# A change to a kernel

A Trainium2 kernel in Tile for eight cores. Each change is traced through the code before it is run; then its result is given, and at the end why.

## The inputs

From the reference program:

~~~python
kernel_name = 'mk_flamingo_gated_d1_seqx_r2_c312c7'
~~~

The reference program's inputs, by name, type and shape, before any split over the cores:

~~~text
x: bfloat16 [16, 224, 512]
ctx_1024: bfloat16 [16, 750, 512]
g_xattn: bfloat16 [1]
g_ffn: bfloat16 [1]
L0_xattn_Wq: bfloat16 [512, 512]
L0_xattn_Wk: bfloat16 [512, 512]
L0_xattn_Wv: bfloat16 [512, 512]
L0_xattn_Wo: bfloat16 [512, 512]
L0_ffn_w1: bfloat16 [8, 512, 2048]
L0_ffn_b1: bfloat16 [8, 2048]
L0_ffn_w2: bfloat16 [8, 2048, 512]
L0_ffn_b2: bfloat16 [8, 512]
~~~

## The kernel

This version passes the check below.

~~~python
import contextlib
import concourse.bass as bass
import concourse.tile as tile
from concourse import mybir
from concourse.masks import make_identity
from concourse.replica_groups import get_cc_xor_peer_info
BF = mybir.dt.bfloat16
F32 = mybir.dt.float32
AF = mybir.ActivationFunctionType
OP = mybir.AluOpType
ET = mybir.EngineType
D, H, DH, FF = 512, 16, 32, 2048
NB, T, S = 2, 224, 750
NT = 2
M = (128, 96)
KC, NKC = 125, 6
CYC = 0.5128
def input_shard_spec():
    e = ("core_a", "core_b", "hbm")
    return {
        "x": (e, None, None),
        "ctx_1024": (e, None, None),
        "L0_ffn_w1": (e, None, None),
        "L0_ffn_b1": (e, None),
        "L0_ffn_w2": (e, None, None),
        "L0_ffn_b2": (e, None),
    }
F0DMA = True
LOADS = "c0 wk0 x00 wk1 x01 c1 wq wv c3 cl x10 x11 wo b1 ga g b"
BEFORE = {}
ORDER = """
warm ident k000 ld_a00 st_a00 k010 ke000 k030 rs_a00 ke010 ld_a01 st_a01 k020 ke030 xn_a00 k011 rs_a01 ke020 tp_a00
xn_a01 ke011 k021 te_a00 tp_a01 ke021 k001 te_a01 k031 ke001 q00 ke031 q02 qe00 s000:348 qe02 q01 sig0001 v01 qe01
sig0000 s001 ve01 v03 sig0010 sig0011 q03 ve03 s002 qe03 ld_a10 v00 sig0020 cl st_a10 ld_a11 sig0021 s010 st_a11
rs_a10 v13 sig0101 ve00 rs_a11 sig0100 s011 xn_a10 v15 sig0110 xn_a11 te_a10 ve13 te_a11 ld0 sig0111 s012 b1e ve15
k131 sig0120 k110 ke131 sig0121 s020 ke110 tg k111 sig0201 b2t ld1 q10 sig0200 ke111 s021 qe10 v05 sig0211 sig0210
s022 ve05 k101 sig0220 ld2 q11 sig0221 ke101 s030 qe11 v02 sig0300 sig0301 s031 ve02 v04 sig0310 ld3 sig0311 k100 ve04
s032 ke100 pv00 sig0321 pv01 sig0320 pve00 s100 pve01 pv02 sig1000 pv03 sig1001 pve02 s101 pve03 k120 sig1010 q12
sig1011 ke120 s102 qe12 o00 sig1020 sig1021 s110 oe00 o01 sig1101 st_f00 sig1100 v14 oe01 rs_f00 s111 ve14 v10 sig1111
st_f01 sig1110 k121 ve10 rs_f01 s112 xn_f00 v11 sig1120 xn_f01 x1b00 te_f00 ke121 te_f01 sig1121 s120 ve11 v12 enter
sig1200 x1b01 sig1201 k130 ve12 s121 ke130 q13 sig1211 f02 qe13 sig1210 s122 fe02 f05 sig1221 sig1220 f04 fe05 s130
fe04 f00 sig1300 sig1301 f07 fe00 s131 fe07 f01 sig1310 sig1311 f03 fe01 s132 fe03 pv12 sig1320 pv10 sig1321 pve12
pv11 pve10 ge1 pv13 pve11 ge2 f06 pve13 ge0 o10 fe06 o11 oe10 ge3 st_f10 yB0 yB1 oe11 rs_f10 yB2 yB3 st_f11 yA0 yeB
rs_f11 yA1 xn_f10 sendB xn_f11 x1b10 tp_f10 yA2 te_f10 x1b11 tp_f11 yA3 te_f11 f16 yeA sendA f11 fe16 f13 fe11 f12
fe13 f14 fe12 f17 fe14 f10 fe17 f15 fe10 yE0 fe15 yE1 yE2 yE3 yG0 yeE yG1 sendE yG2 yG3 yF0 yeG yF1 sendG yF2 yF3 yC0
yeF yC1 yC2 sendF yC3 yD0 yeC yD1 yD2 yD3 yeD sendC sendD
"""
class Plan:
    def __init__(self):
        self.emit = {}
    def add(self, name, eng, dur, emit, **scheduling):
        self.emit[name] = emit
def kernel(tc: tile.TileContext, ins: dict, outs: list) -> None:
    nc = tc.nc
    out = outs[0]
    x_in, ctx_in = ins["x"], ins["ctx_1024"]
    wq, wk, wv, wo = (ins["L0_xattn_W" + c] for c in "qkvo")
    w1_in, b1_in, w2_in, b2_in = (ins["L0_ffn_" + c] for c in ("w1", "b1", "w2", "b2"))
    ctx_rows = ctx_in.rearrange("b s d -> (b s) d")
    st = contextlib.ExitStack()
    with st:
        sb = st.enter_context(tc.sbuf_pool(name="sb", bufs=1))
        rot = st.enter_context(tc.sbuf_pool(name="rot", bufs=2))
        pp = st.enter_context(tc.sbuf_pool(name="pp", bufs=4))
        gen = st.enter_context(tc.psum_pool(name="gen", bufs=2))
        scp = st.enter_context(tc.psum_pool(name="scp", bufs=3))
        ident = sb.tile([128, 128], BF, name="ident")
        warm = sb.tile([128, 192], BF, name="warm")
        wkT = sb.tile([128, 4, 512], BF, name="wkT")
        wqT = sb.tile([128, 4, 512], BF, name="wqT")
        wvT = sb.tile([128, 4, 512], BF, name="wvT")
        woT = sb.tile([128, 4, 512], BF, name="woT")
        ctxT = sb.tile([128, 4, 1504], BF, name="ctxT")
        ctxL = sb.tile([128, 4, 16], BF, name="ctxL")
        xs = [sb.tile([128, NT, D], BF, name=f"xs{b}") for b in range(NB)]
        w1 = sb.tile([128, 4, FF], BF, name="w1")
        w2 = sb.tile([128, 16, D], BF, name="w2")
        b1r = sb.tile([128, 16], BF, name="b1r")
        b1c = sb.tile([128, 16], F32, name="b1c")
        b2b = sb.tile([128, D], BF, name="b2b")
        b2t = sb.tile([128, D], F32, name="b2t")
        gb = sb.tile([128, 2], BF, name="gb")
        tg = sb.tile([128, 2], F32, name="tg")
        mhalf = sb.tile([128, 2], F32, name="mhalf")
        scr = sb.tile([128, 2], F32, name="scr")
        kT = sb.tile([128, 4, 1500], BF, name="kT")
        V = sb.tile([128, 12, D], BF, name="V")
        qT = [sb.tile([128, 4, T], BF, name=f"qT{b}") for b in range(NB)]
        xnT = [sb.tile([128, 4, T], BF, name=f"xnT{b}") for b in range(NB)]
        x2T = xnT
        oT = [sb.tile([128, 4, T], BF, name=f"oT{b}") for b in range(NB)]
        x1 = [[sb.tile([128, D], F32, name=f"x1_{b}{t}") for t in range(NT)] for b in range(NB)]
        pre = sb.tile([128, 16, T], F32, name="pre", tag="preh")
        hT = [sb.tile([128, 16, T], BF, name="hT0"), None]
        groups = {"f": 1, "h": 2, "q": 4}
        pieces = [("A", 0, "f", 0, 512), ("B", 0, "h", 0, 256), ("C", 0, "q", 0, 128),
                  ("D", 1, "q", 0, 128), ("E", 1, "f", 0, 256), ("F", 1, "f", 256, 512), ("G", 1, "h", 0, 256)]
        first_tok = {"f": 0, "h": 128, "q": 192}
        wide = [sb.tile([128, 8, D], BF, name="wide0"), None]
        half = [sb.tile([128, 8, 256], BF, name=f"half{i}") for i in range(2)]
        narrow = [sb.tile([96, 8, D], BF, name=f"narrow{b}") for b in range(NB)]
        def landing(piece):
            key, b, grp, lo, hi = piece
            if grp != "f":
                return narrow[b][0:64, :, :] if grp == "h" else narrow[b][64:96, :, :]
            return wide[0][:] if b == 0 else half[lo // 256][:]
        mm = nc.tensor.matmul
        P = Plan()
        live = {}
        tr = nc.sync.dma_start_transpose
        def xload(b, t):
            nc.sync.dma_start(out=xs[b][:M[t], t, :], in_=x_in[b, 128 * t:128 * t + M[t], :])
        def ctx(lo, hi):
            return lambda: tr(out=ctxT[:, :, lo:hi], in_=ctx_rows[lo:hi, :])
        def weight(to, src, lo=0, hi=D):
            return lambda: tr(out=to[:, :, lo:hi], in_=src[lo:hi, :])
        loads = dict(
            c0=(448, ctx(0, 448)), c1=(304, ctx(448, 752)), c3=(736, ctx(752, 1488)),
            wk0=(256, weight(wkT, wk, 0, 256)), wk1=(256, weight(wkT, wk, 256, 512)),
            wq=(512, weight(wqT, wq)), wv=(512, weight(wvT, wv)), wo=(512, weight(woT, wo)),
            cl=(16, lambda: tr(out=ctxL[:], in_=ctx_rows[1484:1500, :])),
            x00=(-128, lambda: xload(0, 0)), x01=(-96, lambda: xload(0, 1)), x10=(-128, lambda: xload(1, 0)), x11=(-96, lambda: xload(1, 1)),
            ga=(-20, lambda: nc.sync.dma_start(out=gb[:, 0:1], in_=ins["g_xattn"][:].unsqueeze(0).to_broadcast([128, 1]))),
            g=(-20, lambda: nc.sync.dma_start(out=gb[:, 1:2], in_=ins["g_ffn"][:].unsqueeze(0).to_broadcast([128, 1]))),
            b1=(16, lambda: tr(out=b1r[:], in_=b1_in[:, :].rearrange("a (c p) -> (a c) p", p=128))),
            b=(-128, lambda: nc.sync.dma_start(out=b2b[:], in_=b2_in[:, :].to_broadcast([128, D]))))
        arrive, end, was = {}, 1000, None
        for name in LOADS.split():
            rows, start = loads[name]
            start()
            end += {(1, 1): 280, (0, 1): 190, (1, 0): 105, (0, 0): 190}.get((was, rows > 0), 245)
            end += 3.5 * rows if rows > 0 else -2.85 * rows
            was = int(rows > 0)
            end += 700 if name == "cl" else 0
            arrive[name] = end + 950
        w1v = w1_in[0].rearrange("(c p) f -> p c f", p=128)
        w2v = w2_in[0].rearrange("(c p) d -> p c d", p=128)
        nc.vector.memset(warm[:], 0.0)
        nc.vector.memset(mhalf[:], -0.5)
        nc.scalar.activation(scr[:], mhalf[:], AF.Sigmoid)
        make_identity(nc, ident[:])
        def filler(w):
            cols = live.pop("fill", 0)
            while cols > 32:
                n = min(cols, 192)
                mm(w[:, 0:n], lhsT=warm[:, 0:128], rhs=warm[:, 0:n], start=True, stop=True)
                cols -= n
        def psum(key, shape, dt=F32):
            t = gen.tile(shape, dt, name="g_" + key, tag="gen")
            live[key] = t
            if dt is F32 and len(shape) == 2 and shape[1] == 512:
                filler(t)
            live.pop("fill", 0)
            return t
        def warmup():
            w = psum("warm", [128, 512])
            for _ in range(24):
                mm(w[:, 0:192], lhsT=warm[:, 0:128], rhs=warm[:], start=True, stop=True)
        P.add("warm", "PE", 4200, warmup, prio=0, take={"gen": 1}, give={"gen": 1}, at=600)
        small = {}
        def ln(tag, src, b, t, deps, prio):
            m = M[t]
            def stats():
                s6 = rot.tile([m, 6], F32, name="s6_" + tag, tag="s6")
                mv = sb.tile([m, 2], F32, name="mv_" + tag)
                ve = sb.tile([m, 1], F32, name="ve_" + tag)
                small[tag] = dict(mv=mv, ve=ve)
                nc.vector.bn_stats(out=s6[:], in_=src())
                nc.vector.bn_aggr(out=mv[:], in_=s6[:])
                nc.vector.tensor_scalar(out=ve[:], in0=mv[:, 1:2], scalar1=1e-5, scalar2=None, op0=OP.add)
            P.add("st_" + tag, "DVE", 1000, stats, deps=deps, prio=prio)
            def rstd():
                r = sb.tile([m, 1], F32, name="rs_" + tag)
                small[tag]["rs"] = r
                nc.gpsimd.tensor_tensor(out=r[:], in0=small[tag]["ve"][:], in1=mhalf[:m, 0:1], op=OP.pow)
            P.add("rs_" + tag, "POOL", 505, rstd, deps=["st_" + tag], prio=prio)
            def norm():
                xn = rot.tile([m, D], BF, name="xn_" + tag, tag="xn")
                small[tag]["xn"] = xn
                nc.vector.tensor_scalar(out=xn[:], in0=src(), scalar1=small[tag]["mv"][:, 0:1],
                                        scalar2=small[tag]["rs"][:], op0=OP.subtract, op1=OP.mult)
            P.add("xn_" + tag, "DVE", 456, norm, deps=["rs_" + tag], prio=prio)
        def transposes(tag, dst, t, prio, by_dma):
            m, cols = M[t], slice(128 * t, 128 * t + M[t])
            if by_dma:
                P.add("te_" + tag, "SP", 100, lambda: nc.sync.dma_start_transpose(out=dst[:, :, cols], in_=small[tag]["xn"][:]),
                      deps=["xn_" + tag], prio=prio, lat=2900)
                return
            def pe():
                p = psum("T" + tag, [128, 4, m], BF)
                for k in range(4):
                    nc.tensor.transpose(p[:, k, :], small[tag]["xn"][:, k * 128:(k + 1) * 128], ident[:m, :m])
            P.add("tp_" + tag, "PE", 260, pe, deps=["xn_" + tag, "ident"], prio=prio, take={"gen": 1}, lat=200)
            def ev():
                nc.vector.tensor_copy(out=dst[:, :, cols], in_=live["T" + tag][:])
            P.add("te_" + tag, "DVE", 310, ev, deps=["tp_" + tag], prio=prio, give={"gen": 1})
        P.add("ident", "POOL", 10, lambda: None, prio=0, at=700)
        for n, (wt, wv_, lo) in enumerate(((w1, w1v, 0), (w1, w1v, 1), (w2, w2v, 0), (w2, w2v, 1))):
            def wload(n=n, wt=wt, wv_=wv_, lo=lo):
                cut = (slice(None), slice(None), slice(lo * 1024, lo * 1024 + 1024)) if n < 2 else (slice(None), slice(lo * 8, lo * 8 + 8))
                nc.sync.dma_start(out=wt[cut], in_=wv_[cut])
            P.add(f"ld{n}", "SP", 3180, wload, deps=[], after=["te_a11"] if n == 0 else [f"ld{n - 1}"], lat=2000)
        def gate():
            nc.scalar.activation(tg[:], gb[:], AF.Tanh)
        P.add("tg", "ACT", 300, gate, prio=3, at=arrive["g"])
        P.add("b1e", "DVE", 120, lambda: nc.vector.tensor_copy(out=b1c[:], in_=b1r[:]), prio=1, at=arrive["b1"])
        P.add("b2t", "POOL", 1534, lambda: nc.gpsimd.tensor_scalar(out=b2t[:], in0=b2b[:], scalar1=tg[:, 1:2], scalar2=None, op0=OP.mult),
              deps=["tg"], prio=3, at=arrive["b"])
        P.add("cl", "DVE", 120, lambda: nc.vector.tensor_copy(out=ctxT[:, :, 1488:1500], in_=ctxL[:, :, 4:16]), prio=2, at=arrive["cl"])
        for b in range(NB):
            for t in range(NT):
                tag = f"a{b}{t}"
                src = (lambda b=b, t=t: xs[b][:M[t], t, :])
                dep_at = arrive[f"x{b}{t}"]
                P.add(f"ld_{tag}", "POOL", 1, lambda: None, prio=0, at=dep_at, lat=0)
                ln(tag, src, b, t, [f"ld_{tag}"], 1 if b == 0 else 3)
                transposes(tag, xnT[b], t, 1 if b == 0 else 3.2, b == 1)
            for g in range(4):
                def qpe(b=b, g=g):
                    p = psum(f"q{b}{g}", [128, 512])
                    for k in range(4):
                        mm(p[:, 0:T], lhsT=wqT[:, k, g * 128:(g + 1) * 128], rhs=xnT[b][:, k, :], start=k == 0, stop=k == 3)
                def qev(b=b, g=g):
                    nc.vector.tensor_copy(out=qT[b][:, g, :], in_=live[f"q{b}{g}"][:, 0:T])
                P.add(f"q{b}{g}", "PE", 4 * T * CYC, qpe, deps=[f"te_a{b}{t}" for t in range(NT)],
                      prio=(1.5 if b == 0 else 4.0) + g * 0.2, at=arrive["wq"], take={"gen": 1}, lat=200)
                P.add(f"qe{b}{g}", "DVE", 298, qev, deps=[f"q{b}{g}"], prio=1.5, give={"gen": 1})
                for hf in range(2):
                    lo, hi = ((0, 448), (448, 750)) if b == 0 else ((750, 1125), (1125, 1500))
                    lo, hi = (lo, hi)[hf] if isinstance(lo, tuple) else (lo, hi)
                    early = b == 0
                    def kpe(b=b, g=g, hf=hf, lo=lo, hi=hi, early=early):
                        if early:
                            p = scp.tile([128, 2, 512], F32, name=f"k{b}{g}{hf}", tag="sc")[:, 0, :]
                            filler(p)
                            p = p[:, 0:hi - lo]
                            live[f"k{b}{g}{hf}"] = p
                        else:
                            p = psum(f"k{b}{g}{hf}", [128, hi - lo])
                        for k in range(4):
                            mm(p, lhsT=wkT[:, k, g * 128:(g + 1) * 128], rhs=ctxT[:, k, lo:hi], start=k == 0, stop=k == 3)
                    def kev(b=b, g=g, hf=hf, lo=lo, hi=hi, early=early):
                        src = live[f"k{b}{g}{hf}"]
                        if early:
                            nc.scalar.copy(out=kT[:, g, lo:hi], in_=src)
                        else:
                            nc.vector.tensor_copy(out=kT[:, g, lo:hi], in_=src[:])
                    at = max(arrive["wk0" if g < 2 else "wk1"], arrive[("c0", "c1")[hf] if b == 0 else ("c3", "cl")[hf]])
                    slots = {"sc": 2} if early else {"gen": 1}
                    P.add(f"k{b}{g}{hf}", "PE", 4 * (hi - lo) * (CYC if b or hf else 0.43), kpe, deps=["cl"] if b and hf else [],
                          prio=(1.6 if b == 0 else 4.0) + g * 0.2, at=at, take=slots, lat=200)
                    P.add(f"ke{b}{g}{hf}", "ACT" if early else "DVE", 370 if early else 455, kev, deps=[f"k{b}{g}{hf}"], prio=1.6 if b == 0 else 3, give=slots)
            for c in range(NKC):
                lo = b * S + c * KC
                def vpe(b=b, c=c, lo=lo):
                    p = psum(f"v{b}{c}", [128, D])
                    for k in range(4):
                        mm(p[:KC, :], lhsT=ctxT[:, k, lo:lo + KC], rhs=wvT[:, k, :], start=k == 0, stop=k == 3)
                def vev(b=b, c=c):
                    nc.vector.tensor_copy(out=V[:KC, b * NKC + c, :], in_=live[f"v{b}{c}"][:KC, :])
                P.add(f"v{b}{c}", "PE", 4 * D * CYC, vpe, deps=["cl"] if b else [], prio=2.9 if b == 0 else 4.9,
                      at=max(arrive["wv"], arrive["c1" if b == 0 else "c3"]), take={"gen": 1}, lat=200)
                P.add(f"ve{b}{c}", "DVE", 598, vev, deps=[f"v{b}{c}"], prio=3, give={"gen": 1})
        for b in range(NB):
            for g in range(4):
                for dc in range(3):
                    first = dc == 0
                    def spe(b=b, g=g, dc=dc, first=first):
                        if first:
                            live[f"pt{b}{g}"] = pp.tile([128, 4, NKC, T], BF, name=f"pt{b}{g}", tag="pt")
                        tl = [scp.tile([128, 2, 512], F32, name=f"s{b}{g}{dc}{i}", tag="sc") for i in range(2)]
                        live[f"s{b}{g}{dc}"] = tl
                        for j in range(2):
                            lo = b * S + (dc * 2 + j) * KC
                            for q in range(4):
                                mm(tl[q // 2][:KC, q % 2, j * T:(j + 1) * T],
                                   lhsT=kT[32 * q:32 * q + 32, g, lo:lo + KC], rhs=qT[b][32 * q:32 * q + 32, g, :],
                                   start=True, stop=True, tile_position=(32 * q, 0))
                    deps = [f"qe{b}{g}", f"ke{b}{g}0"] + ([f"ke{b}{g}1"] if dc else [])
                    if b == 0 and dc == 0:
                        deps = [f"qe{b}{g}", f"ke{b}{g}0"]
                    P.add(f"s{b}{g}{dc}", "PE", 230, spe, deps=deps, prio=0.0, lat=200,
                          take={"sc": 4, **({"pt": 1} if first else {})}, mode="row",
                          after=[live["prev_s"]] if "prev_s" in live else [])
                    live["prev_s"] = f"s{b}{g}{dc}"
                    for i in range(2):
                        def sig(b=b, g=g, dc=dc, i=i):
                            nc.scalar.activation(live[f"pt{b}{g}"][:KC, 2 * i:2 * i + 2, 2 * dc:2 * dc + 2, :].rearrange("p h c q -> p h (c q)"),
                                                 live[f"s{b}{g}{dc}"][i][:KC, :, 0:2 * T], AF.Sigmoid, scale=DH ** -0.5)
                        P.add(f"sig{b}{g}{dc}{i}", "ACT", 798, sig, deps=[f"s{b}{g}{dc}"], prio=5 + b, give={"sc": 2})
                def pv(b=b, g=g):
                    p = psum(f"pv{b}{g}", [128, T])
                    for c in range(NKC):
                        for q in range(4):
                            hd = (4 * g + q) * DH
                            mm(p[32 * q:32 * q + 32, :], lhsT=V[:KC, b * NKC + c, hd:hd + DH],
                               rhs=live[f"pt{b}{g}"][:KC, q, c, :], start=c == 0, stop=c == NKC - 1, tile_position=(0, 32 * q))
                def pve(b=b, g=g):
                    nc.vector.tensor_copy(out=oT[b][:, g, :], in_=live[f"pv{b}{g}"][:])
                nxt = 4 * b + g + 1
                P.add(f"pv{b}{g}", "PE", 690, pv, deps=[f"sig{b}{g}{dc}{i}" for dc in range(3) for i in range(2)] + [f"ve{b}{c}" for c in range(NKC)],
                      prio=-1, after=[f"s{nxt // 4}{nxt % 4}1"] if nxt < 8 else [], take={"gen": 1}, give={"pt": 1}, mode="col", lat=200)
                P.add(f"pve{b}{g}", "DVE", 298, pve, deps=[f"pv{b}{g}"], prio=1, give={"gen": 1})
            for t in range(NT):
                m = M[t]
                def ope(b=b, t=t, m=m):
                    p = psum(f"o{b}{t}", [128, D])
                    for g in range(4):
                        mm(p[:m, :], lhsT=oT[b][:, g, 128 * t:128 * t + m], rhs=woT[:, g, :], start=g == 0, stop=g == 3)
                def oev(b=b, t=t, m=m):
                    nc.vector.scalar_tensor_tensor(out=x1[b][t][:m, :], in0=live[f"o{b}{t}"][:m, :], scalar=tg[:m, 0:1],
                                                   in1=xs[b][:m, t, :], op0=OP.mult, op1=OP.add)
                P.add(f"o{b}{t}", "PE", 4 * D * CYC, ope, deps=[f"pve{b}{g}" for g in range(4)] + ["tg"], prio=1.0,
                      at=arrive["wo"], take={"gen": 1}, lat=200)
                P.add(f"oe{b}{t}", "DVE", 663, oev, deps=[f"o{b}{t}"], prio=0.5, give={"gen": 1})
                tag = f"f{b}{t}"
                ln(tag, (lambda b=b, t=t, m=m: x1[b][t][:m, :]), b, t, [f"oe{b}{t}"], 0.6)
                transposes(tag, x2T[b], t, 0.8, F0DMA and b == 0)
                P.add(f"x1b{b}{t}", "POOL", 1217, lambda b=b, t=t, m=m: nc.gpsimd.tensor_tensor(
                    out=x1[b][t][:m, :], in0=x1[b][t][:m, :], in1=b2t[:m, :], op=OP.add), deps=[f"xn_{tag}", "b2t"], prio=5)
            for fp in range(8):
                def f1(b=b, fp=fp):
                    p = psum(f"f{b}{fp}", [128, 2, T])
                    for j in range(2):
                        f = 2 * fp + j
                        for k in range(4):
                            mm(p[:, j, :], lhsT=w1[:, k, f * 128:(f + 1) * 128], rhs=x2T[b][:, k, :], start=k == 0, stop=k == 3)
                P.add(f"f{b}{fp}", "PE", 8 * T * CYC, f1, deps=[f"te_f{b}{t}" for t in range(NT)] + ["ld0" if fp < 4 else "ld1"], prio=5.0 + b + 0.01 * fp, take={"gen": 1}, lat=200)
                if b == 0:
                    def fe(b=b, fp=fp):
                        for j in range(2):
                            f = 2 * fp + j
                            nc.vector.tensor_scalar(out=pre[:, f, :], in0=live[f"f{b}{fp}"][:, j, :], scalar1=b1c[:, f:f + 1], scalar2=None, op0=OP.add)
                    P.add(f"fe{b}{fp}", "DVE", 716, fe, deps=[f"f{b}{fp}", "b1e"], prio=4, give={"gen": 1})
                else:
                    def fe(b=b, fp=fp):
                        if hT[b] is None:
                            hT[b] = sb.tile([128, 16, T], BF, name="hT1", tag="preh")
                        for j in range(2):
                            f = 2 * fp + j
                            nc.scalar.activation(hT[b][:, f, :], live[f"f{b}{fp}"][:, j, :], AF.Gelu_apprx_tanh, bias=b1c[:, f:f + 1])
                    P.add(f"fe{b}{fp}", "ACT", 662, fe, deps=[f"f{b}{fp}", "b1e"], after=["ge3"], prio=7, give={"gen": 1})
            if b == 0:
                for i in range(4):
                    def ge(i=i):
                        nc.scalar.activation(hT[0][:, 4 * i:4 * i + 4, :], pre[:, 4 * i:4 * i + 4, :], AF.Gelu_apprx_tanh)
                    P.add(f"ge{i}", "ACT", 840 + (1300 if i == 0 else 0), ge, deps=[f"fe0{fp}" for fp in (2 * i, 2 * i + 1)], after=["sig1321"], prio=0)
        for c, piece in enumerate(pieces):
            key, b, grp, lo, hi = piece
            w, split = hi - lo, groups[grp]
            n, tok = 128 // split, first_tok[grp]
            for kq in range(4):
                def f2(kq=kq, key=key, b=b, lo=lo, hi=hi, w=w, split=split, n=n, tok=tok):
                    if kq == 0:
                        psum("y" + key, [128, w])
                    p = live["y" + key]
                    for f in range(4 * kq, 4 * kq + 4):
                        for q in range(split):
                            at = dict(tile_position=(0, n * q)) if split > 1 else {}
                            mm(p[n * q:n * q + n, :], lhsT=hT[b][:, f, tok:tok + n], rhs=w2[:, f, D // split * q + lo:D // split * q + hi],
                               start=f == 0, stop=f == 15, **at)
                deps = ["ld2" if kq < 2 else "ld3"]
                deps += [f"ge{i}" for i in range(kq + 1)] if b == 0 else [f"fe1{fp}" for fp in range(2 * kq + 2)]
                after = [f"y{key}{kq - 1}"] if kq else [f"y{BEFORE[key]}3"] if key in BEFORE else []
                P.add(f"y{key}{kq}", "PE", 4 * w * CYC, f2, deps=deps, after=after, prio=7.0 + c - 0.01 * kq,
                      take={"gen": 1} if kq == 0 else None, lat=200 if kq == 3 else 0, mode=None if split == 1 else split)
            def yev(key=key, b=b, lo=lo, hi=hi, split=split, n=n, tok=tok, to=landing(piece)):
                y, t, row = live["y" + key], tok // 128, tok % 128
                w = hi - lo
                for q in range(split):
                    cols = slice(w * q, w * q + w) if split > 1 else slice(0, w)
                    res = x1[b][t][row:row + n, w * q:w * q + w] if split > 1 else x1[b][t][:, lo:hi]
                    nc.vector.scalar_tensor_tensor(out=to[:, 0, cols], in0=y[n * q:n * q + n, :], scalar=tg[n * q:n * q + n, 1:2],
                                                   in1=res, op0=OP.mult, op1=OP.add)
            P.add(f"ye{key}", "DVE", (130 + 1.04 * w) * split, yev, deps=[f"y{key}3", f"x1b{b}{0 if grp == 'f' else 1}"], prio=0.3, give={"gen": 1})
        allout = out.rearrange("(r b) t d -> b t r d", b=NB)
        sem_of = {p[0]: n for n, p in enumerate(pieces)}
        def collect():
            if "cc" not in live:
                live["cc"] = st.enter_context(tc.collective(replica_groups=[list(range(8))],
                                                            shared_outs=[e[:] for e in [wide[0]] + half + narrow], sems=len(pieces)))
            return live["cc"]
        def store(key, b, grp, lo, hi):
            n, tok = 128 // groups[grp], first_tok[grp]
            lo, hi = (lo, hi) if grp == "f" else (0, D)
            nc.sync.dma_start(out=allout[b, tok:tok + n, :, lo:hi], in_=landing((key, b, grp, lo, hi)))
        P.add("enter", "POOL", 200, collect, at=40000, after=["te_a11", "te_f00", "te_f01"] if F0DMA else ["te_a11"], prio=0)
        for n, piece in enumerate(pieces):
            key = piece[0]
            def send(n=n, key=key, piece=piece):
                cc = collect()
                sem = cc.sems[sem_of[key]]
                ev = landing(piece)
                for arm in tc.SwitchCoreId([ET.Pool, ET.SP], n=512):
                    r = arm.logical % 8
                    if r:
                        to = get_cc_xor_peer_info(arm.logical, r, node_id_4=arm.node_id_4)
                        cc.remote_dma(ev[:, r, :], ev[:, 0, :], remote_sem=sem, pid=to.peer_pid,
                                      routing_id=to.peer_routing_id, dma_engine_mask=to.peer_dma_mask)
                    else:
                        inc = 0
                        if n == 0:
                            cc.wait_entry_barrier(synchronizes=[ev])
                        for q in range(1, 8):
                            back = get_cc_xor_peer_info(arm.logical + q, q, node_id_4=arm.node_id_4)
                            inc += bin(back.peer_dma_mask).count("1")
                        cc.wait_inc(sem, inc, acquire=[ev])
                        store(*piece)
            kb = 128 // groups[piece[2]] * (D if piece[2] != "f" else piece[4] - piece[3]) // 512
            P.add(f"send{key}", "POOL", 300, send, deps=[f"ye{key}", "enter"], prio=1, lat=1600 + 19 * kb)
            P.add(f"store{key}", "DMA", 22.75 * kb, lambda: None, deps=[f"send{key}"])
        with tc.manual_schedule(engines={ET.PE, ET.Activation, ET.DVE, ET.Pool, ET.SP}):
            for item in ORDER.split():
                name, _, cols = item.partition(":")
                if cols:
                    live["fill"] = int(cols)
                P.emit[name]()
~~~

## The check

Each version is built for the chip and then run in the instruction-level simulator with its race detector on. The run must end, and the outputs must be finite and agree with the reference within bounds. A version can fail by a data race, a semaphore race, a deadlock, NaN or inf, wrong values, a read of memory that it has not written, or a refusal by the build. The simulator fills memory that was never written with NaN and refuses most reads of bytes that still belong to an earlier tile. Tile gives a tile its slot at its first write; tiles of one tag take their slots in the order in which the code first writes them, while other ready work may be reordered; a deadlock over slots is found when the kernel is built.

## Change 1, to the kernel above

~~~diff
--- before.py
+++ after.py
@@ -43,7 +43,7 @@
 pv11 pve10 ge1 pv13 pve11 ge2 f06 pve13 ge0 o10 fe06 o11 oe10 ge3 st_f10 yB0 yB1 oe11 rs_f10 yB2 yB3 st_f11 yA0 yeB
 rs_f11 yA1 xn_f10 sendB xn_f11 x1b10 tp_f10 yA2 te_f10 x1b11 tp_f11 yA3 te_f11 f16 yeA sendA f11 fe16 f13 fe11 f12
 fe13 f14 fe12 f17 fe14 f10 fe17 f15 fe10 yE0 fe15 yE1 yE2 yE3 yG0 yeE yG1 sendE yG2 yG3 yF0 yeG yF1 sendG yF2 yF3 yC0
-yeF yC1 yC2 sendF yC3 yD0 yeC yD1 yD2 yD3 yeD sendC sendD
+yeF yC1 yC2 sendF yC3 yD0 yeC yD1 yD2 yD3 yeD yaD sendC ypD sendD
 """
 class Plan:
     def __init__(self):
@@ -368,10 +368,22 @@
                 y, t, row = live["y" + key], tok // 128, tok % 128
                 w = hi - lo
                 for q in range(split):
+                    if key == "D" and q == split - 1:
+                        continue
                     cols = slice(w * q, w * q + w) if split > 1 else slice(0, w)
                     res = x1[b][t][row:row + n, w * q:w * q + w] if split > 1 else x1[b][t][:, lo:hi]
                     nc.vector.scalar_tensor_tensor(out=to[:, 0, cols], in0=y[n * q:n * q + n, :], scalar=tg[n * q:n * q + n, 1:2],
                                                    in1=res, op0=OP.mult, op1=OP.add)
+            if key == "D":
+                last = sb.tile([128, 128], F32, name="last")
+                def scaled(n=n, split=split, tok=tok):
+                    q, row = n * (split - 1), tok % 128
+                    nc.scalar.activation(last[row:row + n, :], live["yD"][q:q + n, :], AF.Identity, scale=tg[q:q + n, 1:2])
+                def added(b=b, n=n, tok=tok, to=landing(piece)):
+                    row = tok % 128
+                    nc.gpsimd.tensor_tensor(out=to[:, 0, 384:512], in0=last[row:row + n, :], in1=x1[b][1][row:row + n, 384:512], op=OP.add)
+                P.add("yaD", "ACT", 350, scaled, deps=["yD3"])
+                P.add("ypD", "POOL", 380, added, deps=["yaD"])
             P.add(f"ye{key}", "DVE", (130 + 1.04 * w) * split, yev, deps=[f"y{key}3", f"x1b{b}{0 if grp == 'f' else 1}"], prio=0.3, give={"gen": 1})
         allout = out.rearrange("(r b) t d -> b t r d", b=NB)
         sem_of = {p[0]: n for n, p in enumerate(pieces)}
~~~

### Trace

1. Hunks in order.
   - ORDER tail: after `yeD` come `yaD sendC ypD sendD`.
   - `yev`: a `continue` for `key == "D" and q == split - 1`.
   - `yev`, key D: a new tile `last` [128,128] F32 in pool `sb` (bufs=1), plus two closures, `scaled` (ScalarE, reads PSUM tile `yD`, writes `last`) and `added` (GpSimd, reads `last` and `x1[1][1]`, writes `to[:, 0, 384:512]`). Both are registered by `P.add` from inside `yev`.

2. Are the names `yaD` and `ypD` present in `P.emit` when the ORDER loop reaches them? The loop runs `P.emit[name]()` item by item. `yeD` runs `yev`, whose body calls `P.add("yaD", ...)`, and that sets `self.emit[name] = emit`. `yaD` and `ypD` come later in ORDER, so the lookups succeed. The body runs only when `yeD` is emitted, long after all the building loops have ended. That timing matters for any name which is not a bound parameter.

3. Geometry of piece D. `("D", 1, "q", 0, 128)` gives w=128, split=4, n=32, tok=192. In `yev` that makes t=1 and row=64. The trips of the DVE loop are:
   - q=0: y[0:32] goes to columns 0:128.
   - q=1: y[32:64] goes to columns 128:256.
   - q=2: y[64:96] goes to columns 256:384.
   - q=3: this trip is now skipped. It was y[96:128] to columns 384:512 of narrow[1] partitions 64..95.

   The replacement must therefore write narrow[1][64:96, 0, 384:512].

4. Operands of `scaled`. Its defaults `n=n, split=split, tok=tok` are evaluated inside `yev`, where all three are parameters: 32, 4 and 192. Thus q=96 and row=64. It reads `live["yD"][96:128, :]`, 32 x 128 fp32, with scale `tg[96:128, 1:2]`, and writes `last[64:96, :]`, 32 x 128 fp32. ScalarE may read PSUM and takes a [P,1] scale pointer. The `f == 15` matmuls of yD3 have written that quadrant. Shapes agree and the scale column is the same one that the removed DVE trip used, so this half is sound.

5. Does ScalarE reading yD collide with the DVE reads in the same bank? The DVE trips touch quadrants 0 to 2 and ScalarE touches quadrant 3. The Trainium skill's PSUM page says different quadrants of one bank may be accessed at the same time, so the collision question closes there. Every access goes through a tracked tile as well.

6. Operands of `added`. Its header is `def added(b=b, n=n, tok=tok, to=landing(piece))`. b, n and tok are `yev` parameters: 1, 32 and 192. Is `piece` one too? The header of `yev` is `yev(key=key, b=b, lo=lo, hi=hi, split=split, n=n, tok=tok, to=landing(piece))`. It has no `piece` parameter. Its own `to` default was evaluated during the loop, when `piece` was still D. The new default is evaluated when `yev` runs, and there `piece` is a free variable of `kernel`.

7. What value does that free variable hold then? `for c, piece in enumerate(pieces)` ends on G. `for n, piece in enumerate(pieces)` rebinds it and also ends on G. The dictionary for `sem_of` uses `p`, and nothing printed rebinds `piece` before ORDER is walked. So `piece = ("G", 1, "h", 0, 256)`. `landing` then has grp "h" and b=1, and returns `narrow[b][0:64, :, :]`.

8. `nc.gpsimd.tensor_tensor` in `added`, with real shapes:
   - out = narrow[1][0:64, 0, 384:512], which is 64 x 128.
   - in0 = last[64:96, :], which is 32 x 128.
   - in1 = x1[1][1][64:96, 384:512], which is 32 x 128.

   The output has 64 partitions against 32 in both inputs. An elementwise instruction carries a single `num_active_channels`, as the Trainium skill's SBUF page says, so it cannot describe these operands. The builder's shape check is not printed, but a 64-against-32 elementwise operation has no legal encoding.

9. If the mismatch did slip through, what follows? narrow[1][64:96, 0, 384:512] would have no writer, because the DVE trip was skipped and `added` went to partitions 0 and up. `sendD` sends `ev[:, 0, :]` of narrow[1][64:96], so it would read unwritten bytes. The write would also land on G's landing area after `sendG`. That is a second-line failure, behind the malformed instruction.

10. Space: `last` adds 512 B per partition to an already full SBUF, so the total is added in bytes, padded to 32:
    - ident 256, warm 384, four attention weights 16384, ctxT 12032, ctxL 128, xs 4096: 33280.
    - w1 and w2 32768, b1r and b1c 96, b2b and b2t 3072, four tiny tiles 128: 69344.
    - kT 12000, V 12288, qT, xnT and oT 10752: 104384.
    - x1 8192, preh 14336, hT0 7168: 134080.
    - wide 8192, half 8192, narrow 16384: 166848.
    - s6 64, xn 2048, pt 4 x 10752 = 43008: 211968.
    - mv, ve and rs, 8 tags x 96 = 768: 212736.

    The usable size, 224 KiB less the 16 KiB scratch, is 212992. The passing kernel leaves 256 B, and with `last` the total is 213248, over by 256. This rests on the 32-byte padding of the many tiny tiles and on a size given as approximate. It is therefore likely rather than proven, but it points to a build refusal as well.

11. Remaining places. `ypD` follows `sendC` on the Pool queue and `sendD` comes after both, so no cycle shows in the order. The PSUM tile yD is the last `gen` tile, so nothing waits for its slot. The GpSimd operands are all in SBUF, with no PSUM operand. These places close.

12. Weighing. The late-bound `piece` makes `added` pair a 64-partition output with 32-partition inputs on every schedule, and it is met while the kernel is being traced. The SBUF total is independently over by 256 B and would be met at allocation, also in the build. Unwritten bytes under `sendD` would matter only if both were accepted. The forecast is that the build refuses the kernel, first on the mismatched operands of the GpSimd add.

Verdict before the run: the build refuses it (chance of passing: 3 in 100).

### Result

The version was refused by the build.

~~~text
ValueError: Not enough space for pool "pp" with 42 kb per partition, max_allocated=0 in MemoryType.SB. There was 41.59375 kb per partition left
Pool allocated at kernel.py:85
~~~

## Trying a fix

Step 10 found it, with different slack: `pp` needs 42 kb, finds 41.59375, and lacks 416 B; without the 512 B of `last`, 96 B would remain. Tag `xn` offers a dead 1024 B slot. Steps 6 to 9 err: the block stands in the loop, where `piece` is D.

~~~diff
--- before.py
+++ after.py
@@ -376,5 +376,5 @@
                                                    in1=res, op0=OP.mult, op1=OP.add)
             if key == "D":
-                last = sb.tile([128, 128], F32, name="last")
+                last = rot.tile([128, 128], F32, name="last", tag="xn")
                 def scaled(n=n, split=split, tok=tok):
                     q, row = n * (split - 1), tok % 128
~~~

`last` fits in a 1024 B `xn` slot, so the space total returns to that of the passing kernel. The early `tile()` call takes no slot; the first write in `yaD` does, after `tp_f10` last read the earlier tile. All operands of the add are 32 x 128 from partition 64. The remaining risk is that `ypD` reads `x1[1][1]` on other Q7 cores than wrote it in `x1b11`; Tile's wait should cover that. Chance of passing: 80 in 100.

The patched version passed the check.

The run confirms that the version builds and passes with `last` in an `xn` slot and `to=landing(piece)` unchanged; it was not run on a chip. The patch cures the shortage and keeps the change whole, giving up only the slot of its own that `last` had. No other place had to be mended to pass the check. The pass does not show by what wait `ypD` follows `x1b11` across Q7 cores.

## Why change 1 failed

The message gives the rule: the pools must fit together in a partition, and a pool that finds less than it asks for is refused. A new tag in pool `sb` (`bufs=1`) adds its own slot to that total, however late its first write comes. Before the change these lines were protected only by the small margin that the passing kernel left; a tile that shares a tag and is no larger leaves the total as it was.

On a chip. The build refuses this version, so no program exists and nothing reaches a chip.

The trace in hindsight. The forecast of a refusal was right, but step 12 ranked a wrong cause first. Steps 1, 2 and 4 already place the block in `yev` ("from inside `yev`"); `if key == "D":` stands at the level of `def yev`, so both `P.add` calls run while the loop over pieces runs, and b, n, split and tok are the loop's values, the same numbers. In steps 6 and 8, "evaluated when `yev` runs" and "64 x 128" are false. Step 7 gives the value that `piece` holds when ORDER is walked, but the default was taken earlier, with `piece` at D, so the `narrow[b][0:64, :, :]` of step 7 is not `to`: the output is narrow[1][64:96, 0, 384:512], 32 x 128. Step 9 falls too, since those bytes have a writer. Step 12 repeats "late-bound `piece`" and "over by 256 B". Step 10's "leaves 256 B" and "over by 256" should be 96 and 416; its listed sizes recount correctly, so the 160 B lie outside its list or in the size it took as usable. The patched version passed without any change to `piece`.

To carry over. When a change adds a tile under a new tag to any pool of a nearly full SBUF, count its size once for each slot of its tag, add up every pool in bytes and treat a margin of a few hundred bytes as unproven. Read the indentation of an added block before deciding when its default arguments are evaluated.
